# A change to a kernel

A Trainium2 kernel in Tile for eight cores. Each change is traced through the code before it is run; then its result is given, and at the end why.

## The inputs

From the reference program:

~~~python
kernel_name = 'mk_seq_postln_d1_jaxref_r8_093476'
_drawn_inputs = setup_float32
def setup_float32(seed: int=0):
    np.random.seed(seed)
    _w = jnp.asarray
    def _L0_attn_setup():
        import jax, jax.numpy as jnp
        import numpy as np
        HIDDEN = 256
        HEADS = 16
        HEAD_DIM = HIDDEN // HEADS
        NEG = -10000000000.0
        key = jax.random.key(0)
        k1, k2, k3 = jax.random.split(key, 3)
        x = jax.random.normal(k1, (2, 256, HIDDEN), dtype=jnp.float32)
        w_qkv = jax.random.normal(k2, (HIDDEN, 3 * HIDDEN), dtype=jnp.float32) / np.sqrt(HIDDEN)
        w_out = jax.random.normal(k3, (HIDDEN, HIDDEN), dtype=jnp.float32) / np.sqrt(HIDDEN)
        return {'x': x, 'w_qkv': w_qkv, 'w_out': w_out}
    _L0_attn_in = _L0_attn_setup()
    def _L0_ffn_setup():
        import jax, jax.numpy as jnp
        import numpy as np
        NUM_EXPERTS = 32
        TOP_K = 4
        HIDDEN = 256
        INTER = 96
        key = jax.random.key(0)
        k1, k2, k3, k4 = jax.random.split(key, 4)
        hidden_states = jax.random.normal(k1, (4, 64, HIDDEN), dtype=jnp.float32)
        gate = jax.random.normal(k2, (HIDDEN, NUM_EXPERTS), dtype=jnp.float32) * 0.02
        gate_up_proj = jax.random.normal(k3, (NUM_EXPERTS, HIDDEN, 2 * INTER), dtype=jnp.float32) * 0.02
        down_proj = jax.random.normal(k4, (NUM_EXPERTS, INTER, HIDDEN), dtype=jnp.float32) * 0.02
        return {'hidden_states': hidden_states, 'gate': gate, 'gate_up_proj': gate_up_proj, 'down_proj': down_proj}
    _L0_ffn_in = _L0_ffn_setup()
    _d = {'L0_attn_x': _L0_attn_in['x'], 'L0_attn_w_qkv': _L0_attn_in['w_qkv'], 'L0_attn_w_out': _L0_attn_in['w_out'], 'L0_ffn_gate': _L0_ffn_in['gate'], 'L0_ffn_gate_up_proj': _L0_ffn_in['gate_up_proj'], 'L0_ffn_down_proj': _L0_ffn_in['down_proj']}
    _x0 = _d['L0_attn_x']
    _d['L0_attn_x'] = jax.random.normal(jax.random.fold_in(jax.random.key(0), 1), (4, 512, 256), dtype=_x0.dtype)
    del _x0
    return _d
def setup_float32(seed=0):
    import zlib
    import numpy as np
    out = dict(_drawn_inputs(seed))
    spreads = {}
    factors = {'L0_ffn_gate': 8.0, 'L0_ffn_gate_up_proj': 8.0, 'L0_ffn_down_proj': 8.0}
    for name, (base, spread) in spreads.items():
        noise = np.random.default_rng([zlib.crc32(name.encode()), seed]).standard_normal(out[name].shape)
        drawn = base * np.exp(spread * noise) if base else spread * noise
        out[name] = jnp.asarray(drawn.astype(out[name].dtype))
    for name, factor in factors.items():
        out[name] = (out[name] * factor).astype(out[name].dtype)
    return out
def setup_inputs():
    return {k: jnp.asarray(v).astype(jnp.bfloat16) for k, v in setup_float32(0).items()}
~~~

## The kernel

This version passes the check below.

~~~python
import contextlib
import ml_dtypes
import numpy as np
from concourse import bass, mybir
from concourse.masks import make_identity
from concourse.libnrt import (
    PhysicalAddress,
    get_dma_mask_from_physical,
    logical_to_physical_core_id,
)
FP32 = mybir.dt.float32
BF16 = mybir.dt.bfloat16
I32 = mybir.dt.int32
AF = mybir.ActivationFunctionType
ALU = mybir.AluOpType
AX = mybir.AxisListType
SUM_LIMIT = 1e18
def input_shard_spec():
    return {"L0_attn_x": (("core_a", "core_b"), None, None)}
NEG = -1e30
def mask_table():
    t = np.zeros((2, 128, 384), np.float32)
    k = np.arange(128)
    r = np.arange(64)
    for p in range(2):
        m = np.where(k[:, None] <= 2 * r[None, :] + p, 0.0, NEG)
        t[p, :, 0:64] = m
        t[p, :, 64:128] = m
        for b2 in range(2):
            for kk in range(2):
                if kk < b2:
                    ok = np.ones((64, 128), bool)
                elif kk == b2:
                    ok = k[None, :] <= 2 * r[:, None] + p
                else:
                    ok = np.zeros((64, 128), bool)
                t[p, 64 * b2:64 * b2 + 64, 128 + 128 * kk:256 + 128 * kk] = np.where(ok, 0.0, NEG)
    return t.astype(ml_dtypes.bfloat16)
def gather_route(arm):
    rank = arm.logical % 8
    base = arm.logical - rank
    def phys(r):
        return logical_to_physical_core_id(base + r, arm.node_id_4, trn_type="TRN2")
    lead = phys(0)
    masks = [get_dma_mask_from_physical(phys(r), lead) for r in range(8)]
    return rank, PhysicalAddress.from_phys(lead, node_id=arm.node_id_4), masks
def kernel(tc, ins, outs):
    nc = tc.nc
    x_d = ins["L0_attn_x"]
    wqkv_d = ins["L0_attn_w_qkv"]
    wout_d = ins["L0_attn_w_out"]
    gate_d = ins["L0_ffn_gate"]
    gup_d = ins["L0_ffn_gate_up_proj"]
    dwn_d = ins["L0_ffn_down_proj"]
    out = outs[0]
    mask_d = nc.inline_tensor(mask_table())
    with contextlib.ExitStack() as st:
        cp = st.enter_context(tc.sbuf_pool(name="const", bufs=1))
        wk = st.enter_context(tc.sbuf_pool(name="work", bufs=2))
        hp = st.enter_context(tc.sbuf_pool(name="hwork", bufs=8))
        big = st.enter_context(tc.psum_pool(name="big", bufs=3))
        accp = st.enter_context(tc.psum_pool(name="accp", bufs=1))
        miscp = st.enter_context(tc.psum_pool(name="miscp", bufs=1))
        wqkvr = wqkv_d.rearrange("(p c) n -> p c n", c=2)
        xr = x_d[0].rearrange("(t p) h -> p t h", p=128)
        wqk_raw = cp.tile([128, 2, 2, 256], BF16, name="wqk_raw")
        x_sb = cp.tile([128, 4, 256], BF16, name="x_sb")
        wv = cp.tile([128, 2, 256], BF16, name="wv")
        nc.sync.dma_start(out=x_sb[:, 0:2], in_=xr[:, 0:2])
        nc.scalar.dma_start(out=wqk_raw[:, :, 1], in_=wqkvr[:, :, 256:512])
        nc.sync.dma_start(out=wqk_raw[:, :, 0], in_=wqkvr[:, :, 0:256])
        nc.scalar.dma_start(out=x_sb[:, 2:4], in_=xr[:, 2:4])
        nc.sync.dma_start(out=wv[:], in_=wqkvr[:, :, 512:768])
        par = nc.sync.partition_id() % 2
        mask_all = cp.tile([128, 384], BF16, name="mask")
        nc.sync.dma_start(out=mask_all[:], in_=mask_d[bass.ds(par, 1), :, :])
        cmask = mask_all[:, 128:384]
        gate = cp.tile([128, 2, 32], BF16, name="gate")
        wout = cp.tile([128, 2, 256], BF16, name="wout")
        x_loc = cp.tile([128, 2, 256], BF16, name="x_loc")
        xq = x_d[0].rearrange("(t i q) h -> q i t h", q=2, i=128)
        wgu = []
        dwn = cp.tile([128, 8, 3, 256], BF16, name="dwn")
        def load_experts(q):
            w = cp.tile([128, 2, 2, 8, 96], BF16, name=f"wgu{q}")
            for c in range(2):
                for gu in range(2):
                    nc.sync.dma_start(out=w[:, c, gu],
                                      in_=gup_d[8 * q:8 * q + 8, c::2, 96 * gu:96 * gu + 96].rearrange("e p f -> p e f"))
            wgu.append(w)
            nc.sync.dma_start(
                out=dwn[:, 2 * q:2 * q + 2],
                in_=dwn_d[8 * q:8 * q + 8].rearrange("(g a) (b j) d -> (a b) g j d", a=4, j=3),
            )
        nc.sync.dma_start(out=wout[:], in_=wout_d.rearrange("(p c) n -> p c n", c=2))
        nc.sync.dma_start(out=x_loc[:], in_=xq[bass.ds(par, 1)])
        nc.sync.dma_start(out=gate[:], in_=gate_d.rearrange("(p c) n -> p c n", c=2))
        for q in range(4):
            load_experts(q)
        warm = cp.tile([128, 512], BF16, name="warm")
        ident = cp.tile([128, 128], BF16, name="ident")
        wqk = cp.tile([128, 2, 2, 16, 32], BF16, name="wqk")
        P_A = cp.tile([128, 16, 256], BF16, name="P_A")
        P_B = cp.tile([128, 16, 512], BF16, name="P_B")
        V = cp.tile([128, 4, 16, 17], BF16, name="V")
        xTh = [cp.tile([128, 2, 256], BF16, name=f"xT{i}") for i in range(2)]
        iota = cp.tile([128, 4, 32], mybir.dt.uint32, name="iota")
        econ = cp.tile([128, 4], FP32, name="econ")
        mhalf = cp.tile([128, 1], FP32, name="mhalf")
        kones = cp.tile([128, 1], FP32, name="kones")
        kfix = cp.tile([128, 1], FP32, name="kfix")
        ones = cp.tile([128, 1], BF16, name="ones")
        e4 = cp.tile([128, 32], BF16, name="e4")
        E128 = cp.tile([128, 32, 32], BF16, name="E128")
        def constants_1():
            nc.vector.memset(warm[:], 0.0)
            make_identity(nc, ident[:])
            nc.vector.memset(wqk[:, :, 0, :, 16:32], 0.0)
            nc.gpsimd.memset(wqk[:, :, 1, :, 16:32], 0.0)
            for i in range(2):
                nc.vector.memset(xTh[i][:], 0.0)
            nc.gpsimd.memset(P_A[:, :, 0:64], 0.0)
            nc.gpsimd.memset(V[:, :, :, 16:17], 1.0)
            nc.gpsimd.iota(iota[:], pattern=[[0, 4], [1, 32]], base=0, channel_multiplier=0)
            nc.gpsimd.memset(econ[:], float(np.e))
            nc.gpsimd.memset(mhalf[:], -0.5)
            nc.gpsimd.memset(ones[:], 1.0)
        def constants_2():
            nc.gpsimd.memset(P_B[:, :, 0:64], 0.0)
            nc.vector.reduce_sum(out=kones[:], in_=ident[:].rearrange("p (j d) -> p j d", d=32)[:, :, 16:17], axis=AX.XY)
            nc.vector.tensor_scalar(out=kfix[:], in0=kones[:], scalar1=1e38, scalar2=-1e38, op0=ALU.mult, op1=ALU.add)
            nc.vector.tensor_tensor(out=kfix[:], in0=kfix[:], in1=kones[:], op=ALU.add)
            with nc.allow_low_precision("sums of one entry"):
                nc.vector.reduce_sum(out=e4[:], in_=ident[:].rearrange("p (k e) -> p e k", k=4), axis=AX.X)
            nc.gpsimd.tensor_copy(out=E128[:], in_=e4[:, :, None].to_broadcast([128, 32, 32]))
        ppar = nc.tensor.partition_id() % 2
        kT = cp.tile([128, 4, 512], BF16, name="kT")
        qT = cp.tile([128, 4, 256], BF16, name="qT")
        mine = cp.tile([128, 2, 256], BF16, name="mine")
        def keep_warm(ap, n=1):
            for _ in range(n):
                nc.tensor.matmul(ap, lhsT=warm[:, 0:128], rhs=warm[:, 0:ap.free_size()], start=True, stop=True)
        def xh(hf):
            return xTh[hf][:]
        def own(hf, c):
            return xTh[hf][:, c, :].rearrange("p (i q) -> p q i", q=2)[:, bass.ds(ppar, 1), :]
        def transpose_x(hf, n):
            pt = miscp.tile([128, 1024], BF16, name="misc")
            if n:
                keep_warm(pt[:].bitcast(FP32), n)
                for i in range(2):
                    for c in range(2):
                        nc.tensor.matmul(pt[:].bitcast(FP32)[:, 0:128], lhsT=warm[:, 0:128], rhs=own(i, c), start=True, stop=True)
            for c in range(2):
                for t in range(2):
                    nc.tensor.transpose(pt[:, 256 * c + 128 * t:256 * c + 128 * t + 128], x_sb[:, 2 * hf + t, c::2], ident[:])
            nc.vector.tensor_copy(out=xh(hf), in_=pt[:, 0:512].rearrange("p (c n) -> p c n", c=2))
        def project(hf, gp, warm_n=0):
            g0 = 2 * gp
            if hf:
                pk = accp.tile([128, 512], FP32, name="acc")[:]
                pq = miscp.tile([128, 256], FP32, name="misc")[:]
            else:
                both = big.tile([128, 2, 512], FP32, name="big")
                pk, pq = both[:, 0, :], both[:, 1, 0:256]
                if warm_n:
                    keep_warm(pk, warm_n)
            for s in range(2):
                for c in range(2):
                    nc.tensor.matmul(pk[:, 256 * s:256 * s + 256], lhsT=wqk[:, c, 1, 4 * (g0 + s):4 * (g0 + s) + 4, :],
                                     rhs=xh(hf)[:, c, :], start=(c == 0), stop=(c == 1))
            for s in range(2):
                for c in range(2):
                    nc.tensor.matmul(pq[:, 128 * s:128 * s + 128], lhsT=wqk[:, c, 0, 4 * (g0 + s):4 * (g0 + s) + 4, :],
                                     rhs=own(hf, c), start=(c == 0), stop=(c == 1))
            nc.vector.tensor_copy(out=kT[:, g0:g0 + 2, 256 * hf:256 * hf + 256], in_=pk.rearrange("p (g n) -> p g n", g=2))
            q_out = qT[:, g0:g0 + 2, 128 * hf:128 * hf + 128]
            q_in = pq.rearrange("p (g n) -> p g n", g=2)
            if hf:
                nc.vector.tensor_copy(out=q_out, in_=q_in)
            else:
                nc.scalar.copy(out=q_out, in_=q_in)
        def project_v(hf):
            pvt = miscp.tile([128, 512], FP32, name="misc")
            for t in range(2):
                for c in range(2):
                    nc.tensor.matmul(pvt[:, 256 * t:256 * t + 256], lhsT=xh(hf)[:, c, 128 * t:128 * t + 128], rhs=wv[:, c, :],
                                     start=(c == 0), stop=(c == 1))
            return pvt
        def copy_v(hf, pvt):
            nc.vector.tensor_copy(out=V[:, 2 * hf:2 * hf + 2, :, 0:16], in_=pvt[:].rearrange("p (t h d) -> p t h d", t=2, d=16))
        flags = cp.tile([1, 2], I32, name="flags")
        def check_sums(t, po, rc):
            worst = wk.tile([128, 16, 1], FP32, name="worst")
            nc.vector.tensor_tensor(out=worst[:], in0=po[:, :, 16:17], in1=rc[:], op=ALU.max)
            bad = wk.tile([128, 16], BF16, name="bad")
            nc.vector.tensor_scalar(out=bad[:], in0=worst[:].rearrange("p h o -> p (h o)"), scalar1=SUM_LIMIT, scalar2=None, op0=ALU.is_gt)
            return bad
        def raise_flag(t, bad):
            pf = miscp.tile([1, 16], FP32, name="misc")
            nc.tensor.matmul(pf[:], lhsT=ones[:], rhs=bad[:], start=True, stop=True)
            with nc.allow_low_precision("small counts"):
                nc.vector.reduce_max(out=flags[:, t:t + 1], in_=pf[:], axis=AX.X)
        def score_tiles(n, mask_ap, mask_out):
            ps = [big.tile([128, 2, 512], FP32, name="big") for _ in range(2)]
            for jp in range(2):
                if n:
                    keep_warm(ps[jp][:, 0, 0:n])
                for jj in range(2):
                    nc.tensor.matmul(mask_out(ps[jp], jj), lhsT=ident[:], rhs=mask_ap, start=True, stop=False, skip_group_check=True)
            return ps
        def score(ps, g, j, col, k0, q0, n):
            rows = slice(32 * j, 32 * j + 32)
            nc.tensor.matmul(ps[j // 2][:, j % 2, col:col + n], lhsT=kT[rows, g, k0:k0 + 128], rhs=qT[rows, g, q0:q0 + n],
                             start=False, stop=True, tile_position=(32 * j, 0), skip_group_check=True)
        def scores_A(gp, n=0):
            ps = score_tiles(n, mask_all[:, None, 0:128].to_broadcast([128, 2, 128]),
                             lambda p, jj: p[:, jj, 0:384].rearrange("p (s k) -> p s k", s=2)[:, :, 0:128])
            for s in range(2):
                for w0, k0, q0, nq in ((64, 0, 0, 128), (0, 128, 64, 64)):
                    for j in range(4):
                        score(ps, 2 * gp + s, j, 192 * s + w0, k0, q0, nq)
            for jp in range(2):
                dst = P_A[:].rearrange("p (gp s jp jj) k -> p gp jp jj s k", gp=2, s=2, jp=2)[:, gp, jp, :, :, 64:256]
                nc.scalar.activation(out=dst, in_=ps[jp][:, :, 0:384].rearrange("p b (s k) -> p b s k", s=2),
                                     func=AF.Exp, scale=0.25)
        def scores_B(g, n=0):
            ps = score_tiles(n, mask_all[:, 0:128].rearrange("p (n k) -> p n k", k=64),
                             lambda p, jj: p[:, jj, :].rearrange("p (n k) -> p n k", k=64)[:, 0:6:5, :])
            for kt in range(4):
                for j in range(4):
                    nq = 64 if kt == 3 else 128
                    score(ps, g, j, 0 if kt == 3 else 64 + 128 * kt, 128 * kt, 256 - nq, nq)
            for jp in range(2):
                h0 = 4 * g + 2 * jp
                nc.scalar.activation(out=P_B[:, h0:h0 + 2, 64:512], in_=ps[jp][:, :, 0:448], func=AF.Exp, scale=0.25)
        def subtract_max(t):
            nk = 4 if t else 2
            with tc.sbuf_pool(name=f"fb{t}", bufs=1) as fp:
                mx = fp.tile([128, 16], FP32, name="mx")
                m2 = fp.tile([128, 2], FP32, name="m2")
                sm = fp.tile([128, 2, 256], FP32, name="sm")
                for g in range(4):
                    for jp in range(2):
                        ps = big.tile([128, 2, 512], FP32, name="big")
                        for jj in range(2):
                            j = 2 * jp + jj
                            rows = slice(32 * j, 32 * j + 32)
                            nc.tensor.matmul(ps[:, jj, 0:128 * nk], lhsT=qT[rows, g, 128 * t:128 * t + 128],
                                             rhs=kT[rows, g, 0:128 * nk], start=True, stop=True, tile_position=(32 * j, 0))
                        h0 = 4 * g + 2 * jp
                        nc.vector.tensor_tensor(out=sm[:], in0=ps[:, :, 128 * nk - 256:128 * nk],
                                                in1=cmask[:, None, :].to_broadcast([128, 2, 256]), op=ALU.add)
                        nc.vector.reduce_max(out=mx[:, h0:h0 + 2], in_=sm[:], axis=AX.X)
                        if t:
                            nc.vector.reduce_max(out=m2[:], in_=ps[:, :, 0:256], axis=AX.X)
                            nc.vector.tensor_tensor(out=mx[:, h0:h0 + 2], in0=mx[:, h0:h0 + 2], in1=m2[:], op=ALU.max)
                nc.vector.tensor_scalar(out=kT[:], in0=kT[:], scalar1=kfix[:], scalar2=None, op0=ALU.max)
                nm = fp.tile([128, 16, 32], BF16, name="nm")
                nc.vector.memset(nm[:], 0.0)
                nc.vector.tensor_scalar(out=nm[:, :, 16:17], in0=mx[:, :, None], scalar1=-1.0, scalar2=None, op0=ALU.mult)
                pn = miscp.tile([128, 4, 128], BF16, name="misc")
                for g in range(4):
                    nc.tensor.transpose(pn[:, g, :], nm[:, 4 * g:4 * g + 4, :].rearrange("p h d -> p (h d)"), ident[:])
                qh = qT[:, :, 128 * t:128 * t + 128]
                nc.vector.tensor_tensor(out=qh, in0=qh, in1=pn[:], op=ALU.add)
        def pv(t, po, heads):
            P = P_B if t else P_A
            nk = 4 if t else 2
            for h in heads:
                for kt in range(nk):
                    z = 0 if kt == nk - 1 else 128 + 128 * kt
                    nc.tensor.matmul(po[:, h, :], lhsT=P[:, h, z:z + 128], rhs=V[:, kt, h, :],
                                     start=(kt == 0), stop=(kt == nk - 1))
        def normalise(t, po):
            rc = wk.tile([128, 16, 1], FP32, name="rc")
            nc.vector.reciprocal(out=rc[:], in_=po[:, :, 16:17])
            at = wk.tile([128, 16, 16], BF16, name="at")
            nc.vector.tensor_tensor(out=at[:], in0=po[:, :, 0:16], in1=rc[:].to_broadcast([128, 16, 16]), op=ALU.mult)
            return at, rc
        def transpose_attn(at):
            ptr = miscp.tile([128, 2, 128], BF16, name="misc")
            atf = at[:].rearrange("p h d -> p (h d)")
            for c in range(2):
                nc.tensor.transpose(ptr[:, c, :], atf[:, c::2], ident[:])
            aT = wk.tile([128, 2, 128], BF16, name="aT")
            nc.vector.tensor_copy(out=aT[:], in_=ptr[:])
            return aT
        def out_project(t, aT, py):
            nc.tensor.matmul(py, lhsT=ident[:], rhs=x_loc[:, t, :], start=True, stop=False)
            for c in range(2):
                nc.tensor.matmul(py, lhsT=aT[:, c, :], rhs=wout[:, c, :], start=False, stop=(c == 1))
        def ln(py, between=None):
            stt = wk.tile([128, 6], FP32, name="stt")
            nc.vector.bn_stats(out=stt[:], in_=py)
            mv = wk.tile([128, 2], FP32, name="mv")
            nc.vector.bn_aggr(out=mv[:], in_=stt[:])
            rs = wk.tile([128, 1], FP32, name="rs")
            ve = wk.tile([128, 1], FP32, name="ve")
            nc.vector.tensor_scalar(out=ve[:], in0=mv[:, 1:2], scalar1=1e-5, scalar2=None, op0=ALU.add)
            nc.gpsimd.tensor_tensor(out=rs[:], in0=ve[:], in1=mhalf[:], op=ALU.pow)
            if between:
                between()
            return mv, rs
        def norm1_hi(py, between=None):
            mv, rs = ln(py, between)
            hl = wk.tile([128, 2, 256], BF16, name="hl")
            nc.vector.tensor_scalar(out=hl[:, 0, :], in0=py, scalar1=mv[:, 0:1], scalar2=rs[:], op0=ALU.subtract, op1=ALU.mult)
            return hl, mv, rs
        def norm1_lo(t, py, hl, mv, rs):
            x1 = wk.tile([128, 256], FP32, name="x1")
            if t:
                nmr = wk.tile([128, 1], FP32, name="nmr")
                nc.vector.tensor_scalar(out=nmr[:], in0=mv[:, 0:1], scalar1=rs[:], scalar2=-1.0, op0=ALU.mult, op1=ALU.mult)
                nc.scalar.activation(out=x1[:], in_=py, func=AF.Identity, bias=nmr[:], scale=rs[:])
            else:
                nc.vector.tensor_scalar(out=x1[:], in0=py, scalar1=mv[:, 0:1], scalar2=rs[:], op0=ALU.subtract, op1=ALU.mult)
            nc.vector.tensor_tensor(out=hl[:, 1, :], in0=x1[:], in1=hl[:, 0, :], op=ALU.subtract)
        def transpose_h(hl, hT, s):
            ptr = miscp.tile([128, 2, 128], BF16, name="misc")
            for c in range(2):
                nc.tensor.transpose(ptr[:, c, :], hl[:, s, c::2], ident[:])
            nc.vector.tensor_copy(out=hT[:, s], in_=ptr[:])
        def logits(hT):
            pl = miscp.tile([128, 32], FP32, name="misc")
            for s in range(2):
                for c in range(2):
                    nc.tensor.matmul(pl[:], lhsT=hT[:, s, c, :], rhs=gate[:, c, :], start=(s + c == 0), stop=(s + c == 2))
            return pl
        def route_1a(pl):
            mx = wk.tile([128, 8], FP32, name="mx")
            nc.vector.max(out=mx[:], in_=pl[:])
            ix = wk.tile([128, 8], mybir.dt.uint32, name="ix")
            nc.vector.max_index(out=ix[:], in_max=mx[:], in_values=pl[:])
            dm = wk.tile([128, 4], FP32, name="dm")
            nc.vector.tensor_scalar(out=dm[:], in0=mx[:, 0:4], scalar1=mx[:, 0:1], scalar2=None, op0=ALU.subtract)
            oh = wk.tile([128, 4, 32], BF16, name="oh")
            nc.vector.tensor_tensor(out=oh[:], in0=iota[:], in1=ix[:, 0:4, None].to_broadcast([128, 4, 32]), op=ALU.is_equal)
            return dm, oh
        def route_1b(t, dm, oh):
            ex = wk.tile([128, 4], FP32, name="ex")
            sm = wk.tile([128, 1], FP32, name="sm")
            nc.gpsimd.tensor_tensor(out=ex[:], in0=econ[:], in1=dm[:], op=ALU.pow)
            nc.vector.reduce_sum(out=sm[:], in_=ex[:], axis=AX.X)
            rsm = wk.tile([128, 1], FP32, name="rsm")
            nc.vector.reciprocal(out=rsm[:], in_=sm[:])
            ow = wk.tile([128, 4, 32], BF16, name="ow")
            nc.vector.scalar_tensor_tensor(out=ow[:], in0=oh[:], scalar=rsm[:], in1=ex[:, :, None].to_broadcast([128, 4, 32]),
                                           op0=ALU.mult, op1=ALU.mult)
            return ow
        def route_2(ow):
            ptt = miscp.tile([128, 128], BF16, name="misc")
            nc.tensor.transpose(ptt[:], ow[:].rearrange("p k e -> p (k e)"), ident[:])
            rT = wk.tile([128, 128], BF16, name="rT")
            nc.vector.tensor_copy(out=rT[:], in_=ptt[:])
            return rT
        def route_3(rT, R, hf, eng):
            pr = miscp.tile([128, 4, 128], FP32, name="misc")
            for eg in range(4):
                nc.tensor.matmul(pr[:, eg, :], lhsT=E128[:, 16 * hf + 4 * eg:16 * hf + 4 * eg + 4, :], rhs=rT[:], start=True, stop=True)
            if eng == "act":
                nc.scalar.copy(out=R[:, 4 * hf:4 * hf + 4, :], in_=pr[:])
            else:
                nc.vector.tensor_copy(out=R[:, 4 * hf:4 * hf + 4, :], in_=pr[:])
        def residual(po, hl):
            for s in range(2):
                nc.tensor.matmul(po[:], lhsT=ident[:], rhs=hl[:, s, :], start=(s == 0), stop=False)
        def gate_up(hT, eg):
            pg = big.tile([128, 2, 512], FP32, name="big")
            for gu in range(2):
                for j in range(3):
                    for c in range(2):
                        w = wgu[eg // 2][:, c, gu, 4 * (eg % 2):4 * (eg % 2) + 4, :].rearrange("p a f -> p (a f)")[:, j::3]
                        nc.tensor.matmul(pg[:, gu, 128 * j:128 * j + 128], lhsT=w, rhs=hT[:, 0, c, :],
                                         start=(c == 0), stop=(c == 1))
            return pg
        def act_1(pg):
            s = hp.tile([128, 384], BF16, name="s")
            nc.scalar.activation(out=s[:], in_=pg[:, 0, 0:384], func=AF.Silu)
            h1 = hp.tile([128, 384], BF16, name="h1")
            nc.vector.tensor_tensor(out=h1[:], in0=s[:], in1=pg[:, 1, 0:384], op=ALU.mult)
            return h1
        def act_2(h1, R, eg, pool):
            h2 = hp.tile([128, 3, 128], BF16, name="h2")
            eng = nc.gpsimd if pool else nc.vector
            eng.tensor_tensor(out=h2[:], in0=h1[:].rearrange("p (j n) -> p j n", j=3),
                              in1=R[:, eg:eg + 1, :].to_broadcast([128, 3, 128]), op=ALU.mult)
            return h2
        def down(po, h2, eg):
            for j in range(3):
                nc.tensor.matmul(po[:], lhsT=h2[:, j, :], rhs=dwn[:, eg, j, :], start=False, stop=(eg == 7 and j == 2))
        def norm2(t, po):
            mv, rs = ln(po[:])
            nc.vector.tensor_scalar(out=mine[:, t, :], in0=po[:], scalar1=mv[:, 0:1], scalar2=rs[:], op0=ALU.subtract, op1=ALU.mult)
        every = cp.tile([128, 2, 8, 256], BF16, name="every")
        tcc = st.enter_context(tc.collective(replica_groups=[list(range(8))], shared_outs=[every[:]], sems=2))
        def gather(t):
            for arm in tc.SwitchCoreId([mybir.EngineType.Pool, mybir.EngineType.SP], n=256):
                rank, lead, masks = gather_route(arm)
                tcc.remote_dma(every[:, t, rank, :], mine[:, t, :], remote_sem=tcc.sems[t],
                               pid=lead.pnc, routing_id=lead.rid, dma_engine_mask=masks[rank])
                if rank == 0:
                    tcc.wait_inc(tcc.sems[t], sum(m.bit_count() for m in masks), acquire=[every[:, t]])
                    o = out[:, 256 * t:256 * t + 256, :].rearrange("n (i p) h -> i n (p h)", p=2)
                    nc.sync.dma_start(out=o, in_=every[:, t, :, :].rearrange("i (n p) h -> i n (p h)", p=2))
        def emit():
            constants_1()
            nc.vector.tensor_copy(out=wqk[:, :, 1, :, 0:16], in_=wqk_raw[:, :, 1].rearrange("p c (h d) -> p c h d", d=16))
            nc.scalar.copy(out=wqk[:, :, 0, :, 0:16], in_=wqk_raw[:, :, 0].rearrange("p c (h d) -> p c h d", d=16))
            def redo(t, py, silu):
                subtract_max(t)
                if t:
                    for g in range(4):
                        scores_B(g)
                    if silu:
                        nc.scalar.preload_act_table(AF.Silu)
                else:
                    for gp in range(2):
                        scores_A(gp)
                pf = big.tile([128, 2, 512], FP32, name="big")
                po = pf[:, 0, 0:272].rearrange("p (h d) -> p h d", d=17)
                pv(t, po, range(16))
                out_project(t, transpose_attn(normalise(t, po)[0]), py)
            transpose_x(0, 4)
            project(0, 0, 1)
            transpose_x(1, 0)
            project(0, 1)
            scores_A(0)
            constants_2()
            project(1, 0)
            scores_A(1)
            copy_v(0, project_v(0))
            scores_B(0)
            project(1, 1)
            po_a = accp.tile([128, 16, 17], FP32, name="acc")
            pv(0, po_a, range(16))
            at, rc = normalise(0, po_a)
            bad = check_sums(0, po_a, rc)
            scores_B(1)
            raise_flag(0, bad)
            aT = transpose_attn(at)
            pv1 = project_v(1)
            py_a = accp.tile([128, 256], FP32, name="acc")
            out_project(0, aT, py_a[:])
            copy_v(1, pv1)
            flag = nc.values_load(flags[0:1, 0:1], min_val=0, max_val=128)
            with tc.If(flag > 0, preferred_fallthrough_block=False):
                redo(0, py_a[:], False)
            ln_a = norm1_hi(py_a[:])
            hl_a = ln_a[0]
            scores_B(2)
            scores_B(3)
            hT_a = wk.tile([128, 2, 2, 128], BF16, name="hT")
            transpose_h(hl_a, hT_a, 0)
            norm1_lo(0, py_a[:], *ln_a)
            hT, R, hl, h1, h2, po_acc = {0: hT_a}, {}, {0: hl_a}, {}, {}, {}
            def G(k):
                t, eg = divmod(k, 8)
                h1[k] = act_1(gate_up(hT[t], eg))
            def S(k, pool=False):
                t, eg = divmod(k, 8)
                h2[k] = act_2(h1[k], R[t], eg, pool)
            def D(k):
                t, eg = divmod(k, 8)
                if eg == 0:
                    po_acc[t] = (miscp if t else accp).tile([128, 256], FP32, name="misc" if t else "acc")
                    residual(po_acc[t], hl[t])
                down(po_acc[t], h2[k], eg)
            transpose_h(hl_a, hT_a, 1)
            r_a = route_1a(logits(hT_a))
            G(0)
            po_b = accp.tile([128, 16, 17], FP32, name="acc")
            pv(1, po_b, range(16))
            ow_a = route_1b(0, *r_a)
            G(1)
            at, rc = normalise(1, po_b)
            bad = check_sums(1, po_b, rc)
            rT_a = route_2(ow_a)
            raise_flag(1, bad)
            aT = transpose_attn(at)
            R_a = wk.tile([128, 8, 128], BF16, name="R")
            R[0] = R_a
            route_3(rT_a, R_a, 0, "dve")
            S(0)
            py_b = big.tile([128, 2, 512], FP32, name="big")
            out_project(1, aT, py_b[:, 0, 0:256])
            route_3(rT_a, R_a, 1, "act")
            flag_b = nc.values_load(flags[0:1, 1:2], min_val=0, max_val=128)
            with tc.If(flag_b > 0, preferred_fallthrough_block=False):
                redo(1, py_b[:, 0, 0:256], True)
            G(2)
            ln_b = norm1_hi(py_b[:, 0, 0:256], lambda: S(1))
            hl_b = hl[1] = ln_b[0]
            D(0)
            G(3)
            S(2, True)
            D(1)
            hT_b = hT[1] = wk.tile([128, 2, 2, 128], BF16, name="hT")
            transpose_h(hl_b, hT_b, 0)
            norm1_lo(1, py_b[:, 0, 0:256], *ln_b)
            G(4)
            S(3, True)
            D(2)
            transpose_h(hl_b, hT_b, 1)
            G(5)
            r_b = route_1a(logits(hT_b))
            S(4, True)
            D(3)
            G(6)
            ow_b = route_1b(1, *r_b)
            S(5)
            D(4)
            G(7)
            S(6)
            D(5)
            rT_b = route_2(ow_b)
            G(8)
            R_b = R[1] = wk.tile([128, 8, 128], BF16, name="R")
            S(7)
            route_3(rT_b, R_b, 0, "act")
            D(6)
            G(9)
            route_3(rT_b, R_b, 1, "act")
            S(8)
            D(7)
            for k in range(10, 16):
                G(k)
                S(k - 1)
                D(k - 2)
                if k == 10:
                    norm2(0, po_acc[0])
                    gather(0)
            D(14)
            S(15)
            D(15)
            norm2(1, po_acc[1])
            gather(1)
        with tc.manual_schedule():
            emit()
~~~

## The check

Each version is built for the chip and then run in the instruction-level simulator with its race detector on. The run must end, and the outputs must be finite and agree with the reference within bounds. A version can fail by a data race, a semaphore race, a deadlock, NaN or inf, wrong values, a read of memory that it has not written, or a refusal by the build. The simulator fills memory that was never written with NaN and refuses most reads of bytes that still belong to an earlier tile. Tile gives a tile its slot at its first write; tiles of one tag take their slots in the order in which the code first writes them, while other ready work may be reordered; a deadlock over slots is found when the kernel is built.

## Change 1, to the kernel above

~~~diff
--- before.py
+++ after.py
@@ -157,14 +157,16 @@
             nc.vector.tensor_copy(out=xh(hf), in_=pt[:, 0:512].rearrange("p (c n) -> p c n", c=2))
         def project(hf, gp, warm_n=0):
             g0 = 2 * gp
+            t = 2 * hf + gp
             if hf:
                 pk = accp.tile([128, 512], FP32, name="acc")[:]
-                pq = miscp.tile([128, 256], FP32, name="misc")[:]
+                rest = miscp.tile([128, 512], FP32, name="misc")[:]
             else:
                 both = big.tile([128, 2, 512], FP32, name="big")
-                pk, pq = both[:, 0, :], both[:, 1, 0:256]
+                pk, rest = both[:, 0, :], both[:, 1, :]
                 if warm_n:
                     keep_warm(pk, warm_n)
+            pq, pv_ = rest[:, 0:256], rest[:, 256:512]
             for s in range(2):
                 for c in range(2):
                     nc.tensor.matmul(pk[:, 256 * s:256 * s + 256], lhsT=wqk[:, c, 1, 4 * (g0 + s):4 * (g0 + s) + 4, :],
@@ -173,22 +175,21 @@
                 for c in range(2):
                     nc.tensor.matmul(pq[:, 128 * s:128 * s + 128], lhsT=wqk[:, c, 0, 4 * (g0 + s):4 * (g0 + s) + 4, :],
                                      rhs=own(hf, c), start=(c == 0), stop=(c == 1))
+            for c in range(2):
+                nc.tensor.matmul(pv_, lhsT=xh(hf)[:, c, 128 * gp:128 * gp + 128], rhs=wv[:, c, :], start=(c == 0), stop=(c == 1))
             nc.vector.tensor_copy(out=kT[:, g0:g0 + 2, 256 * hf:256 * hf + 256], in_=pk.rearrange("p (g n) -> p g n", g=2))
             q_out = qT[:, g0:g0 + 2, 128 * hf:128 * hf + 128]
             q_in = pq.rearrange("p (g n) -> p g n", g=2)
+            v_out = V[:, t, :, 0:16]
+            v_in = pv_.rearrange("p (h d) -> p h d", d=16)
             if hf:
                 nc.vector.tensor_copy(out=q_out, in_=q_in)
             else:
                 nc.scalar.copy(out=q_out, in_=q_in)
-        def project_v(hf):
-            pvt = miscp.tile([128, 512], FP32, name="misc")
-            for t in range(2):
-                for c in range(2):
-                    nc.tensor.matmul(pvt[:, 256 * t:256 * t + 256], lhsT=xh(hf)[:, c, 128 * t:128 * t + 128], rhs=wv[:, c, :],
-                                     start=(c == 0), stop=(c == 1))
-            return pvt
-        def copy_v(hf, pvt):
-            nc.vector.tensor_copy(out=V[:, 2 * hf:2 * hf + 2, :, 0:16], in_=pvt[:].rearrange("p (t h d) -> p t h d", t=2, d=16))
+            if t == 0:
+                nc.scalar.copy(out=v_out, in_=v_in)
+            else:
+                nc.vector.tensor_copy(out=v_out, in_=v_in)
         flags = cp.tile([1, 2], I32, name="flags")
         def check_sums(t, po, rc):
             worst = wk.tile([128, 16, 1], FP32, name="worst")
@@ -201,8 +202,10 @@
             nc.tensor.matmul(pf[:], lhsT=ones[:], rhs=bad[:], start=True, stop=True)
             with nc.allow_low_precision("small counts"):
                 nc.vector.reduce_max(out=flags[:, t:t + 1], in_=pf[:], axis=AX.X)
-        def score_tiles(n, mask_ap, mask_out):
-            ps = [big.tile([128, 2, 512], FP32, name="big") for _ in range(2)]
+        def pair():
+            return [big.tile([128, 2, 512], FP32, name="big") for _ in range(2)]
+        def score_tiles(n, ps, mask_ap, mask_out):
+            ps = ps or pair()
             for jp in range(2):
                 if n:
                     keep_warm(ps[jp][:, 0, 0:n])
@@ -213,8 +216,8 @@
             rows = slice(32 * j, 32 * j + 32)
             nc.tensor.matmul(ps[j // 2][:, j % 2, col:col + n], lhsT=kT[rows, g, k0:k0 + 128], rhs=qT[rows, g, q0:q0 + n],
                              start=False, stop=True, tile_position=(32 * j, 0), skip_group_check=True)
-        def scores_A(gp, n=0):
-            ps = score_tiles(n, mask_all[:, None, 0:128].to_broadcast([128, 2, 128]),
+        def scores_A(gp, n=0, ps=None):
+            ps = score_tiles(n, ps, mask_all[:, None, 0:128].to_broadcast([128, 2, 128]),
                              lambda p, jj: p[:, jj, 0:384].rearrange("p (s k) -> p s k", s=2)[:, :, 0:128])
             for s in range(2):
                 for w0, k0, q0, nq in ((64, 0, 0, 128), (0, 128, 64, 64)):
@@ -224,8 +227,8 @@
                 dst = P_A[:].rearrange("p (gp s jp jj) k -> p gp jp jj s k", gp=2, s=2, jp=2)[:, gp, jp, :, :, 64:256]
                 nc.scalar.activation(out=dst, in_=ps[jp][:, :, 0:384].rearrange("p b (s k) -> p b s k", s=2),
                                      func=AF.Exp, scale=0.25)
-        def scores_B(g, n=0):
-            ps = score_tiles(n, mask_all[:, 0:128].rearrange("p (n k) -> p n k", k=64),
+        def scores_B(g, n=0, ps=None):
+            ps = score_tiles(n, ps, mask_all[:, 0:128].rearrange("p (n k) -> p n k", k=64),
                              lambda p, jj: p[:, jj, :].rearrange("p (n k) -> p n k", k=64)[:, 0:6:5, :])
             for kt in range(4):
                 for j in range(4):
@@ -234,7 +237,7 @@
             for jp in range(2):
                 h0 = 4 * g + 2 * jp
                 nc.scalar.activation(out=P_B[:, h0:h0 + 2, 64:512], in_=ps[jp][:, :, 0:448], func=AF.Exp, scale=0.25)
-        def subtract_max(t):
+        def subtract_max(t, tiles):
             nk = 4 if t else 2
             with tc.sbuf_pool(name=f"fb{t}", bufs=1) as fp:
                 mx = fp.tile([128, 16], FP32, name="mx")
@@ -242,7 +245,7 @@
                 sm = fp.tile([128, 2, 256], FP32, name="sm")
                 for g in range(4):
                     for jp in range(2):
-                        ps = big.tile([128, 2, 512], FP32, name="big")
+                        ps = tiles[jp]
                         for jj in range(2):
                             j = 2 * jp + jj
                             rows = slice(32 * j, 32 * j + 32)
@@ -278,13 +281,15 @@
             at = wk.tile([128, 16, 16], BF16, name="at")
             nc.vector.tensor_tensor(out=at[:], in0=po[:, :, 0:16], in1=rc[:].to_broadcast([128, 16, 16]), op=ALU.mult)
             return at, rc
-        def transpose_attn(at):
-            ptr = miscp.tile([128, 2, 128], BF16, name="misc")
+        def transpose_attn(at, warm_n=0):
+            ptr = miscp.tile([128, 8, 128], BF16, name="misc")
+            if warm_n:
+                keep_warm(ptr[:].rearrange("p a b -> p (a b)").bitcast(FP32), warm_n)
             atf = at[:].rearrange("p h d -> p (h d)")
             for c in range(2):
                 nc.tensor.transpose(ptr[:, c, :], atf[:, c::2], ident[:])
             aT = wk.tile([128, 2, 128], BF16, name="aT")
-            nc.vector.tensor_copy(out=aT[:], in_=ptr[:])
+            nc.vector.tensor_copy(out=aT[:], in_=ptr[:, 0:2])
             return aT
         def out_project(t, aT, py):
             nc.tensor.matmul(py, lhsT=ident[:], rhs=x_loc[:, t, :], start=True, stop=False)
@@ -316,11 +321,13 @@
             else:
                 nc.vector.tensor_scalar(out=x1[:], in0=py, scalar1=mv[:, 0:1], scalar2=rs[:], op0=ALU.subtract, op1=ALU.mult)
             nc.vector.tensor_tensor(out=hl[:, 1, :], in0=x1[:], in1=hl[:, 0, :], op=ALU.subtract)
-        def transpose_h(hl, hT, s):
-            ptr = miscp.tile([128, 2, 128], BF16, name="misc")
+        def transpose_h(hl, hT, s, warm_n=0):
+            ptr = miscp.tile([128, 8, 128], BF16, name="misc")
+            if warm_n:
+                keep_warm(ptr[:].rearrange("p a b -> p (a b)").bitcast(FP32), warm_n)
             for c in range(2):
                 nc.tensor.transpose(ptr[:, c, :], hl[:, s, c::2], ident[:])
-            nc.vector.tensor_copy(out=hT[:, s], in_=ptr[:])
+            nc.vector.tensor_copy(out=hT[:, s], in_=ptr[:, 0:2])
         def logits(hT):
             pl = miscp.tile([128, 32], FP32, name="misc")
             for s in range(2):
@@ -374,9 +381,11 @@
                         nc.tensor.matmul(pg[:, gu, 128 * j:128 * j + 128], lhsT=w, rhs=hT[:, 0, c, :],
                                          start=(c == 0), stop=(c == 1))
             return pg
-        def act_1(pg):
+        def act_0(pg):
             s = hp.tile([128, 384], BF16, name="s")
             nc.scalar.activation(out=s[:], in_=pg[:, 0, 0:384], func=AF.Silu)
+            return s
+        def act_1(s, pg):
             h1 = hp.tile([128, 384], BF16, name="h1")
             nc.vector.tensor_tensor(out=h1[:], in0=s[:], in1=pg[:, 1, 0:384], op=ALU.mult)
             return h1
@@ -407,130 +416,141 @@
             constants_1()
             nc.vector.tensor_copy(out=wqk[:, :, 1, :, 0:16], in_=wqk_raw[:, :, 1].rearrange("p c (h d) -> p c h d", d=16))
             nc.scalar.copy(out=wqk[:, :, 0, :, 0:16], in_=wqk_raw[:, :, 0].rearrange("p c (h d) -> p c h d", d=16))
-            def redo(t, py, silu):
-                subtract_max(t)
-                if t:
-                    for g in range(4):
-                        scores_B(g)
-                    if silu:
-                        nc.scalar.preload_act_table(AF.Silu)
-                else:
-                    for gp in range(2):
-                        scores_A(gp)
-                pf = big.tile([128, 2, 512], FP32, name="big")
-                po = pf[:, 0, 0:272].rearrange("p (h d) -> p h d", d=17)
-                pv(t, po, range(16))
-                out_project(t, transpose_attn(normalise(t, po)[0]), py)
             transpose_x(0, 4)
             project(0, 0, 1)
             transpose_x(1, 0)
             project(0, 1)
             scores_A(0)
-            constants_2()
             project(1, 0)
             scores_A(1)
-            copy_v(0, project_v(0))
+            project(1, 1)
+            constants_2()
             scores_B(0)
-            project(1, 1)
             po_a = accp.tile([128, 16, 17], FP32, name="acc")
             pv(0, po_a, range(16))
             at, rc = normalise(0, po_a)
             bad = check_sums(0, po_a, rc)
             scores_B(1)
+            aT = transpose_attn(at, 1)
             raise_flag(0, bad)
-            aT = transpose_attn(at)
-            pv1 = project_v(1)
-            py_a = accp.tile([128, 256], FP32, name="acc")
-            out_project(0, aT, py_a[:])
-            copy_v(1, pv1)
+            py_a = accp.tile([128, 512], FP32, name="acc")
+            keep_warm(py_a[:], 1)
+            out_project(0, aT, py_a[:, 0:256])
             flag = nc.values_load(flags[0:1, 0:1], min_val=0, max_val=128)
-            with tc.If(flag > 0, preferred_fallthrough_block=False):
-                redo(0, py_a[:], False)
-            ln_a = norm1_hi(py_a[:])
+            spare = pair()
+            with tc.If(flag > 0):
+                subtract_max(0, spare)
+                for gp in range(2):
+                    scores_A(gp, 0, spare)
+                pof = spare[0][:, 0, 0:272].rearrange("p (h d) -> p h d", d=17)
+                pv(0, pof, range(16))
+                out_project(0, transpose_attn(normalise(0, pof)[0]), py_a[:, 0:256])
+            ln_a = norm1_hi(py_a[:, 0:256])
             hl_a = ln_a[0]
-            scores_B(2)
-            scores_B(3)
+            scores_B(2, 256)
+            scores_B(3, 512)
             hT_a = wk.tile([128, 2, 2, 128], BF16, name="hT")
-            transpose_h(hl_a, hT_a, 0)
-            norm1_lo(0, py_a[:], *ln_a)
-            hT, R, hl, h1, h2, po_acc = {0: hT_a}, {}, {0: hl_a}, {}, {}, {}
+            transpose_h(hl_a, hT_a, 0, 2)
+            norm1_lo(0, py_a[:, 0:256], *ln_a)
+            hT, R, hl, sg, h2, po_acc = {0: hT_a}, {}, {0: hl_a}, {}, {}, {}
             def G(k):
                 t, eg = divmod(k, 8)
-                h1[k] = act_1(gate_up(hT[t], eg))
+                pg = gate_up(hT[t], eg)
+                sg[k] = (act_0(pg), pg)
+            def H(k):
+                sg[k] = act_1(*sg[k])
             def S(k, pool=False):
                 t, eg = divmod(k, 8)
-                h2[k] = act_2(h1[k], R[t], eg, pool)
+                h2[k] = act_2(sg[k], R[t], eg, pool)
             def D(k):
                 t, eg = divmod(k, 8)
                 if eg == 0:
                     po_acc[t] = (miscp if t else accp).tile([128, 256], FP32, name="misc" if t else "acc")
                     residual(po_acc[t], hl[t])
                 down(po_acc[t], h2[k], eg)
+            G(0)
             transpose_h(hl_a, hT_a, 1)
             r_a = route_1a(logits(hT_a))
-            G(0)
             po_b = accp.tile([128, 16, 17], FP32, name="acc")
             pv(1, po_b, range(16))
             ow_a = route_1b(0, *r_a)
+            H(0)
             G(1)
             at, rc = normalise(1, po_b)
             bad = check_sums(1, po_b, rc)
             rT_a = route_2(ow_a)
+            aT = transpose_attn(at)
             raise_flag(1, bad)
-            aT = transpose_attn(at)
-            R_a = wk.tile([128, 8, 128], BF16, name="R")
-            R[0] = R_a
+            R_a = R[0] = wk.tile([128, 8, 128], BF16, name="R")
             route_3(rT_a, R_a, 0, "dve")
-            S(0)
+            H(1)
             py_b = big.tile([128, 2, 512], FP32, name="big")
             out_project(1, aT, py_b[:, 0, 0:256])
             route_3(rT_a, R_a, 1, "act")
             flag_b = nc.values_load(flags[0:1, 1:2], min_val=0, max_val=128)
-            with tc.If(flag_b > 0, preferred_fallthrough_block=False):
-                redo(1, py_b[:, 0, 0:256], True)
+            spare = pair()
+            with tc.If(flag_b > 0):
+                subtract_max(1, spare)
+                for g in range(4):
+                    scores_B(g, 0, spare)
+                nc.scalar.preload_act_table(AF.Silu)
+            with tc.If(flag_b > 0):
+                pof = spare[0][:, 0, 0:272].rearrange("p (h d) -> p h d", d=17)
+                pv(1, pof, range(16))
+                out_project(1, transpose_attn(normalise(1, pof)[0]), py_b[:, 0, 0:256])
             G(2)
+            S(0)
             ln_b = norm1_hi(py_b[:, 0, 0:256], lambda: S(1))
             hl_b = hl[1] = ln_b[0]
             D(0)
             G(3)
+            H(2)
             S(2, True)
             D(1)
             hT_b = hT[1] = wk.tile([128, 2, 2, 128], BF16, name="hT")
             transpose_h(hl_b, hT_b, 0)
             norm1_lo(1, py_b[:, 0, 0:256], *ln_b)
+            H(3)
+            S(3, True)
             G(4)
-            S(3, True)
             D(2)
             transpose_h(hl_b, hT_b, 1)
+            H(4)
+            S(4, True)
             G(5)
             r_b = route_1a(logits(hT_b))
-            S(4, True)
             D(3)
             G(6)
+            H(5)
             ow_b = route_1b(1, *r_b)
             S(5)
             D(4)
             G(7)
+            H(6)
             S(6)
             D(5)
             rT_b = route_2(ow_b)
             G(8)
             R_b = R[1] = wk.tile([128, 8, 128], BF16, name="R")
+            H(7)
             S(7)
             route_3(rT_b, R_b, 0, "act")
             D(6)
             G(9)
             route_3(rT_b, R_b, 1, "act")
+            H(8)
             S(8)
             D(7)
             for k in range(10, 16):
                 G(k)
+                H(k - 1)
                 S(k - 1)
                 D(k - 2)
                 if k == 10:
                     norm2(0, po_acc[0])
                     gather(0)
             D(14)
+            H(15)
             S(15)
             D(15)
             norm2(1, po_acc[1])
~~~

### Trace

1. The diff, hunk by hunk.
- `project`: `rest` is a full bank (misc tile, or bank 1 of `both`), with `pq` in columns 0:256 and `pv_` in 256:512; V is projected and copied there.
- `project_v` and `copy_v` are removed.
- `pair()`, and a `ps` argument through `score_tiles`, `scores_A` and `scores_B`; `subtract_max(t, tiles)`.
- `transpose_attn` and `transpose_h`: `ptr` grows to [128,8,128] BF16, with an optional `keep_warm`.
- `act_1` is split into `act_0` (Silu) and `act_1` (multiply).
- `emit`: `redo` is unrolled around `spare = pair()`, with two `If` blocks for t=1; `constants_2` moves; `py_a` is [128,512]; an `H(k)` step is added; `G`, `S` and `raise_flag` move; `preferred_fallthrough_block` is dropped.

2. V indices. `t = 2 * hf + gp` gives project(0,0)→0, (0,1)→1, (1,0)→2, (1,1)→3. The stationary operand `xh(hf)[:, c, 128*gp:128*gp+128]` holds tokens 256·hf+128·gp onward, which is 128·t. The old code wrote V[2hf+t'] from columns 128·t', so the content is the same. `v_out` is `V[:, t, :, 0:16]`, [128,16,16], and `v_in` is [128,16,16]. Column 16 still comes from the gpsimd memset in `constants_1`. `pv(0)` reads tiles 0 and 1, and `pv(1)` reads 0 to 3; all four projects precede `pv(0)`. All four V tiles are written before any read.

3. Does `pv_` with `start=True` damage `pq` in the same bank? The groups run in sequence: s=0, s=1, then `pv_`, each finished before the next starts. By the Trainium skill's PSUM page, `first_mm` clears bits over the whole bank, not data, and only a later accumulating matmul into an open group would suffer. None is open. Sizes: 512 FP32 is 2048 bytes, one bank.

4. Bank conflicts around the copies. In project(0,1), Scalar reads `pq` and Vector reads `pv_` in one bank. The skill says even read against read on one bank and quadrant collides. Both accesses are to the same tile, and Tile orders any same-bank pair of two engines within a tensor, so the Vector copy waits for the Scalar copy, and both wait for the `pv_` matmul. In project(0,0) both are on Scalar. For hf=1 both are on Vector. `pk` for hf=0 is the other bank of `both`. That question is closed by the tile dependencies.

5. PSUM totals: big is 3×2 banks, acc 1, misc 1, hence 8. `ptr` is 8·128·2 = 2048 bytes, one bank. `py_a` is 512·4 = 2048 bytes, one bank. No growth in bank count.

6. `keep_warm(ptr[:].rearrange(...).bitcast(FP32), n)`: 1024 BF16 becomes 512 FP32; `warm[:, 0:512]` exists and was memset. The transposes then overwrite 0:256 BF16 columns on the same engine, and the copy reads `ptr[:, 0:2]`, exactly those. With `warm_n=0`, only 0:2 is written and read. `keep_warm(py_a[:], 1)` is followed by `out_project` with `start=True` on 0:256, and all later readers use 0:256.

7. `scores_B(2, 256)` and `scores_B(3, 512)`: the warm matmul writes bank 0 of each tile and sets bits. Could the following `start=False` scores add to warm values? The mask matmul on the same bank with `start=True` comes after, clearing the whole bank's bits. It sets columns 0:64 and 320:384; scores at 64:320 and 384:448 overwrite, and masked columns accumulate. Warm products are zero as well. The exp reads 0:448, all covered.

8. Early order and slots. misc: transpose_x(0), transpose_x(1), project(1,0) rest, project(1,1) rest, the attention transpose, then `pf`. acc: pk, pk, `po_a`, `py_a`. Each predecessor's last reader is a Vector copy emitted before the next first write, so bufs=1 gives no cycle. `raise_flag` now follows `transpose_attn`: `bad` is already computed, the aT copy frees misc, then `pf` is written. `constants_2` still precedes the uses of `kfix` and `E128`; the P_B memset of 0:64 precedes `pv(1)` and is disjoint from the exp output 64:512.

9. `spare` at the first `If`. Its tiles are created outside and first written by `subtract_max(0, spare)` inside. The slot is taken at that first write, when scores_B(1)'s pair has been read by its exps. All accesses are inside; when the branch is skipped nothing reads `spare`. Inside, `scores_A(gp, 0, spare)` rewrites the tiles after the previous exp under ordinary tile dependencies; `pof` is bank 0 of spare[0], written by `pv` before `normalise`. A non-empty list keeps `ps or pair()` on the given tiles. After it, scores_B(2) needs two slots, and the accessors of `spare` are done.

10. `spare` at the second `If`: can three slots hold everything? pg(0) is freed by `H(0)`, and pg(1) by `H(1)`, both emitted before `py_b` is first written. Then `py_b` plus two spares is three. Both spares are first written in the first of the two blocks. The second block rewrites spare[0] through `pof`, with the same `flag_b`, so it runs exactly when the first did. P_B is ready there. The Silu table is restored at the end of the first block, and the second has no activation. In this data q and k are about unit variance with 16-wide heads, so sums stay far below 1e18 and the branches are skipped. How Tile places the release of a tile spanning two blocks is not printed.

11. Later slots. G(2) must find a slot while `py_b` is live: the two spares are gone, so there are two free slots. The free-pool allocation need not reuse `py_b`'s. G(2) and G(3) fill them; `H(2)`, then `norm1_lo(1)`, then `H(3)` come before G(4). Afterwards G(5), G(6) then `H(5)`; G(7), `H(6)`; G(8), `H(7)`; G(9), `H(8)`: at most two outstanding. In the loop, k=10 runs G(10), H(9), S(9), D(8); k=12 runs G(12), H(11), S(11), D(10); k=15 runs G(15), H(14), S(14), D(13); then D(14), H(15), S(15), D(15). No cycle.

12. Names and order of `sg`. `G` stores (s, pg), `H` replaces it with h1, and `S` reads it. H(0) and H(1) precede S(0) and S(1); H(2), H(3) and H(4) precede their S; S(0) now precedes D(0) and follows both `route_3` calls that write R_a. G(0) before the second `transpose_h` reads only `hT[:, 0]`, written by the first. pg is in PSUM and `act_1` is on Vector with one PSUM input, which is legal; the gpsimd `act_2` reads only SBUF.

13. Tail: `po_acc[0]` takes acc after `po_b`'s readers. `po_acc[1]` takes misc at D(8), after the last `route_3`, and no later misc tile exists. The gathers and their semaphores are unchanged.

14. Weighing: no fault found. The riskiest new access is the shared `spare` pair across two conditional blocks; `H(0)` and `H(1)` ahead of `py_b`, with both first writes in the first block, close its slot count. The residual doubt is Tile's handling of that lifetime. The forecast is a pass.

Verdict before the run: it passes the check (chance of passing: 83 in 100).

### Result

The version passed the check.

## Why change 1 passed

A near version deadlocked:

~~~text
concourse.bass_interp.DeadlockException: Deadlock detected!
Tile big_856 (needed by I-849, BassTileConditionalBlock from kernel.py::489) is waiting for a slot of tag 'big' (without tag= or offset=, a tile's tag is its name) of pool 'big' (bufs=3); only 1 of that tag's slots is held (by big_825), but this control-flow block can't start until as many are free as its body uses.
If the tiles on a line above must be live at the same time, raise bufs= for their tag or give some of them another tag.
Core 0, ins I-1020, BassTileConditionalBlock from kernel.py::494 deadlocked waiting for instruction I-1017, InstActivation from kernel.py::237 to complete in instruction I-1020
[cut]
~~~

From that version to this one (the hunks that bear on the fault; 2 others are left out):

~~~diff
--- before.py
+++ after.py
@@ -203,6 +203,8 @@
             with nc.allow_low_precision("small counts"):
                 nc.vector.reduce_max(out=flags[:, t:t + 1], in_=pf[:], axis=AX.X)
-        def score_tiles(n, mask_ap, mask_out):
-            ps = [big.tile([128, 2, 512], FP32, name="big") for _ in range(2)]
+        def pair():
+            return [big.tile([128, 2, 512], FP32, name="big") for _ in range(2)]
+        def score_tiles(n, ps, mask_ap, mask_out):
+            ps = ps or pair()
             for jp in range(2):
                 if n:
@@ -226,6 +228,6 @@
                 nc.scalar.activation(out=dst, in_=ps[jp][:, :, 0:384].rearrange("p b (s k) -> p b s k", s=2),
                                      func=AF.Exp, scale=0.25)
-        def scores_B(g, n=0):
-            ps = score_tiles(n, mask_all[:, 0:128].rearrange("p (n k) -> p n k", k=64),
+        def scores_B(g, n=0, ps=None):
+            ps = score_tiles(n, ps, mask_all[:, 0:128].rearrange("p (n k) -> p n k", k=64),
                              lambda p, jj: p[:, jj, :].rearrange("p (n k) -> p n k", k=64)[:, 0:6:5, :])
             for kt in range(4):
@@ -236,5 +238,5 @@
                 h0 = 4 * g + 2 * jp
                 nc.scalar.activation(out=P_B[:, h0:h0 + 2, 64:512], in_=ps[jp][:, :, 0:448], func=AF.Exp, scale=0.25)
-        def subtract_max(t):
+        def subtract_max(t, tiles):
             nk = 4 if t else 2
             with tc.sbuf_pool(name=f"fb{t}", bufs=1) as fp:
@@ -244,5 +246,5 @@
                 for g in range(4):
                     for jp in range(2):
-                        ps = big.tile([128, 2, 512], FP32, name="big")
+                        ps = tiles[jp]
                         for jj in range(2):
                             j = 2 * jp + jj
@@ -487,12 +489,12 @@
             route_3(rT_a, R_a, 1, "act")
             flag_b = nc.values_load(flags[0:1, 1:2], min_val=0, max_val=128)
+            spare = pair()
             with tc.If(flag_b > 0):
-                subtract_max(1)
+                subtract_max(1, spare)
                 for g in range(4):
-                    scores_B(g)
+                    scores_B(g, 0, spare)
                 nc.scalar.preload_act_table(AF.Silu)
             with tc.If(flag_b > 0):
-                pf = big.tile([128, 2, 512], FP32, name="big")
-                pof = pf[:, 0, 0:272].rearrange("p (h d) -> p h d", d=17)
+                pof = spare[0][:, 0, 0:272].rearrange("p (h d) -> p h d", d=17)
                 pv(1, pof, range(16))
                 out_project(1, transpose_attn(normalise(1, pof)[0]), py_b[:, 0, 0:256])
~~~

The easiest break is slots of tag `big`, where `big` has `bufs=3`. When the t=1 branch begins, `py_b` is live, so two slots are left. The message states the rule: a control-flow block "can't start until as many are free as its body uses".

In the near version, `subtract_max(1)` and `scores_B(g)` made new `big` tiles inside the first `If`, and `pf` was made in the second. The message shows `big_856` waiting with one slot held by `big_825` (likely `py_b`). Two free slots were therefore too few for that body. The second block waited behind an exp, I-1017, likely in that first body.

Here `spare = pair()` supplies both tiles. `ps = tiles[jp]`, `scores_B(g, 0, spare)` and `pof = spare[0][:, 0, 0:272]` reuse them, so the two blocks need two slots; with `py_b` that makes three. `H(0)` and `H(1)` come before `py_b` and release the earlier gate-up tiles.

The passing kernel also made these tiles in a branch with `py_b` live, but `redo` kept scores, exps and `pf` in one `If`. No run printed shows why that single body could start with the slots left and the split body could not.

On a chip. No chip run of this version is shown, and a pass in the simulator leaves that open.

The trace in hindsight. The forecast was right. Step 10 decided it: `py_b` plus two spares is three slots, with both first writes in the first block. Step 8 is false in "Each predecessor's last reader is a Vector copy": for `po_a` the last reader in the code is the `tensor_tensor` with `op=ALU.max` in `check_sums`. It is still a Vector instruction emitted before `py_a`'s first write, so the conclusion stands. The result settles step 10's open doubt, Tile's release of a tile spanning two blocks, as far as the build. Step 10's claim that the branches are skipped on this data rested on an estimate, and the pass does not show whether the branch bodies ran.

To carry over. When a conditional body is split or its tiles are reallocated, count the slots of each tag that the whole body uses against those free while outside tiles that it does not touch, such as `py_b` for the first block here, are live; one pair made outside and reused kept the count at two here.
